# A change to a kernel

A Trainium2 kernel in Tile for eight cores. Each change is traced through the code before it is run; then its result is given, and at the end why.

## The inputs

From the reference program:

~~~python
kernel_name = 'mk_conv_preact_d1_conv_nchw128_6e3da5'
_drawn_inputs = setup_float32
def setup_float32(seed: int = 0):
    np.random.seed(seed)
    _w = jnp.asarray
    def _rec_inputs():
        import jax
        import jax.numpy as jnp
        _gk = jax.random.key(0)
        x = 7.22e-05 + 1 * jax.random.normal(jax.random.fold_in(_gk, 1), (16, 128, 64, 64), jnp.float32)
        return x
    x = _rec_inputs()
    def _L0_conv_setup():
        import jax, jax.numpy as jnp
        import numpy as np
        from jax import lax
        HIDDEN = 128
        def skew(x):
            B, C, H, W = x.shape
            Ws = W + H - 1
            rows = jnp.arange(H)[:, None]
            cols = jnp.arange(Ws)[None, :]
            src = cols - rows
            valid = (src >= 0) & (src < W)
            idx = jnp.clip(src, 0, W - 1)[None, None]
            g = jnp.take_along_axis(x, jnp.broadcast_to(idx, (B, C, H, Ws)), axis=3)
            return jnp.where(valid[None, None], g, jnp.zeros((), x.dtype))
        def unskew(y, W):
            B, C, H, Ws = y.shape
            idx = (jnp.arange(W)[None, :] + jnp.arange(H)[:, None])[None, None]
            return jnp.take_along_axis(y, jnp.broadcast_to(idx, (B, C, H, W)), axis=3)
        key = jax.random.key(0)
        k1, k2, k3 = jax.random.split(key, 3)
        C = HIDDEN
        x = jax.random.normal(k1, (16, C, 64, 64), dtype=jnp.float32)
        w_is = jax.random.normal(k2, (4 * C, C), dtype=jnp.float32) * (1.0 / np.sqrt(C))
        b_is = jnp.zeros((4 * C,), dtype=jnp.float32)
        w_ss = jax.random.normal(k3, (4 * C, C, 2), dtype=jnp.float32) * (1.0 / np.sqrt(2 * C))
        b_ss = jnp.zeros((4 * C,), dtype=jnp.float32)
        return {'x': x, 'w_is': w_is, 'b_is': b_is, 'w_ss': w_ss, 'b_ss': b_ss}
    _L0_conv_all = _L0_conv_setup()
    _L0_conv_in = {k: v for k, v in _L0_conv_all.items() if k in ('w_is', 'b_is', 'w_ss', 'b_ss', )}
    del _L0_conv_all
    return {
        "x": x,
        "L0_conv_w_is": _L0_conv_in["w_is"],
        "L0_conv_b_is": _L0_conv_in["b_is"],
        "L0_conv_w_ss": _L0_conv_in["w_ss"],
        "L0_conv_b_ss": _L0_conv_in["b_ss"],
    }
def setup_float32(seed=0):
    import zlib
    import numpy as np
    out = dict(_drawn_inputs(seed))
    spreads = {'L0_conv_b_is': (0.0, 0.1), 'L0_conv_b_ss': (0.0, 0.1)}
    factors = {}
    for name, (base, spread) in spreads.items():
        noise = np.random.default_rng([zlib.crc32(name.encode()), seed]).standard_normal(out[name].shape)
        drawn = base * np.exp(spread * noise) if base else spread * noise
        out[name] = jnp.asarray(drawn.astype(out[name].dtype))
    for name, factor in factors.items():
        out[name] = (out[name] * factor).astype(out[name].dtype)
    return out
def setup_inputs():
    return {k: jnp.asarray(v).astype(jnp.bfloat16) for k, v in setup_float32(0).items()}
~~~

## The kernel

This version passes the check below.

~~~python
import ml_dtypes
import numpy as np
from concourse import mybir
from concourse.libnrt import PhysicalAddress, logical_to_physical_core_id
from concourse.kernels.custom_comms.operand import get_peer_info
BF = mybir.dt.bfloat16
F32 = mybir.dt.float32
ACTF = mybir.ActivationFunctionType
ALU = mybir.AluOpType
EPS = 1e-5
SL = 66
H = 64
W = 64
NT = H + W - 1
CHUNKS = [(0, 16), (16, 32), (32, 48), (48, 56), (56, 62), (62, 64)]
def input_shard_spec():
    return {"x": (("core_a", "core_b", "hbm"), None, None, None)}
def kernel(tc, ins, outs):
    nc = tc.nc
    x = ins["x"]
    w_is, b_is = ins["L0_conv_w_is"], ins["L0_conv_b_is"]
    w_ss, b_ss = ins["L0_conv_w_ss"], ins["L0_conv_b_ss"]
    out = outs[0]
    NB = x.shape[0]
    ident_np = np.eye(128, dtype=np.float32).astype(ml_dtypes.bfloat16)
    ind_np = np.zeros((128, 4, 128), np.float32)
    for k in range(8):
        ind_np[k, k % 4, :] = 1.0
    ind_np = ind_np.reshape(128, 512).astype(ml_dtypes.bfloat16)
    gavg_np = np.kron(np.eye(32), np.full((4, 4), 0.25)).astype(np.float32)
    ident_d = nc.inline_tensor(ident_np, name="ident_c")
    ind_d = nc.inline_tensor(ind_np, name="ind_c")
    gavg_d = nc.inline_tensor(gavg_np, name="gavg_c")
    nch = len(CHUNKS)
    with (
        tc.sbuf_pool(name="const", bufs=1) as cp,
        tc.sbuf_pool(name="work", bufs=2) as wp,
        tc.psum_pool(name="psum", bufs=1) as pp,
    ):
        ident = cp.tile([128, 128], BF, name="ident")
        ind = cp.tile([128, 4, 128], BF, name="ind")
        gavg = cp.tile([128, 128], F32, name="gavg")
        brow = cp.tile([128, 128], BF, name="brow")
        wis_r = cp.tile([128, 4, 128], BF, name="wis_r")
        wss_r = cp.tile([128, 4, 256], BF, name="wss_r")
        wisT = cp.tile([128, 512], BF, name="wisT")
        w0T = cp.tile([128, 512], BF, name="w0T")
        w1T = cp.tile([128, 512], BF, name="w1T")
        xr = [cp.tile([128, H * W], BF, name=f"xr{b}") for b in range(NB)]
        xn = [cp.tile([128, H * W], BF, name=f"xn{b}") for b in range(NB)]
        hist = [cp.tile([128, NT * SL], BF, name=f"hist{b}") for b in range(NB)]
        sA = [cp.tile([128, 128], F32, name=f"sA{b}") for b in range(NB)]
        sB = [cp.tile([128, 128], F32, name=f"sB{b}") for b in range(NB)]
        sC = [cp.tile([128, 128], F32, name=f"sC{b}") for b in range(NB)]
        hp = cp.tile([128, 64], BF, name="hp")
        cpad = cp.tile([128, 64], F32, name="cpad")
        ost = [cp.tile([128, NB, (r1 - r0) * W], BF, name=f"ost{k}") for k, (r0, r1) in enumerate(CHUNKS)]
        recv = [cp.tile([128, 7 * NB, (r1 - r0) * W], BF, name=f"recv{k}") for k, (r0, r1) in enumerate(CHUNKS)]
        nc.scalar.dma_start(out=wss_r[:], in_=w_ss[:, :, :].rearrange("(g o) i k -> o g (i k)", g=4))
        nc.scalar.dma_start(out=ident[:], in_=ident_d[:, :])
        nc.scalar.dma_start(out=wis_r[:], in_=w_is[:, :].rearrange("(g o) i -> o g i", g=4))
        nc.vector.memset(brow[:], 0.0)
        nc.scalar.dma_start(out=brow[0:4, :], in_=b_is[:].rearrange("(g o) -> g o", g=4))
        nc.scalar.dma_start(out=brow[4:8, :], in_=b_ss[:].rearrange("(g o) -> g o", g=4))
        nc.scalar.dma_start(out=ind[:], in_=ind_d[:, :].rearrange("p (g n) -> p g n", g=4))
        nc.scalar.dma_start(out=gavg[:], in_=gavg_d[:, :])
        NQ = 4
        for b in range(NB):
            xv = x[b].rearrange("c h w -> c (h w)")
            for q in range(NQ):
                s = slice(q * 4096 // NQ, (q + 1) * 4096 // NQ)
                nc.sync.dma_start(out=xr[b][:, s], in_=xv[:, s])
        for b in range(NB):
            nc.gpsimd.memset(sA[b][:], 0.0)
            nc.gpsimd.memset(sC[b][:], 0.0)
            nc.gpsimd.memset(hist[b][:].rearrange("p (t s) -> p t s", s=SL)[:, :, 0:1], 0.0)
        def transposes(dst, src):
            pt = pp.tile([128, 512], BF, name="pt", tag="pt")
            for g in range(4):
                nc.tensor.transpose(pt[:, g * 128:(g + 1) * 128], src(g), ident[:])
            nc.vector.tensor_copy(dst[:], pt[:])
        wss_v = wss_r[:].rearrange("p g (i k) -> p g i k", k=2)
        transposes(w0T, lambda g: wss_v[:, g, :, 0])
        transposes(w1T, lambda g: wss_v[:, g, :, 1])
        transposes(wisT, lambda g: wis_r[:, g, :])
        I32 = mybir.dt.int32
        m2 = cp.tile([128, 2, NB], F32, name="m2")
        for b in range(NB):
            st = cp.tile([128, 8, 6], F32, name=f"st{b}")
            for q in range(8):
                nc.vector.bn_stats(out=st[:, q, :], in_=xr[b][:, q * 512:(q + 1) * 512])
            mv = cp.tile([128, 2], F32, name=f"mv{b}")
            nc.vector.bn_aggr(out=mv[:], in_=st[:])
            nc.vector.tensor_copy(m2[:, 0, b:b + 1], mv[:, 0:1])
            nc.vector.scalar_tensor_tensor(out=m2[:, 1, b:b + 1], in0=mv[:, 0:1], scalar=mv[:, 0:1], in1=mv[:, 1:2], op0=ALU.mult, op1=ALU.add)
        pg = pp.tile([128, 2, NB], F32, name="pg", tag="pg")
        nc.tensor.matmul(pg[:], lhsT=gavg[:], rhs=m2[:], start=True, stop=True)
        gm = cp.tile([128, 2, NB], F32, name="gm")
        nc.vector.tensor_copy(gm[:], pg[:])
        sq = cp.tile([128, NB], F32, name="sq")
        var = cp.tile([128, NB], F32, name="var")
        nc.vector.tensor_tensor(out=sq[:], in0=gm[:, 0, :], in1=gm[:, 0, :], op=ALU.mult)
        nc.vector.scalar_tensor_tensor(out=var[:], in0=gm[:, 1, :], scalar=EPS, in1=sq[:], op0=ALU.add, op1=ALU.subtract)
        nc.vector.tensor_scalar(out=var[:], in0=var[:], scalar1=EPS, scalar2=None, op0=ALU.max)
        seed = cp.tile([128, NB], I32, name="seed")
        nc.vector.tensor_single_scalar(out=seed[:], in_=var[:].bitcast(I32), scalar=1, op=ALU.logical_shift_right)
        nc.vector.tensor_scalar(out=seed[:], in0=seed[:], scalar1=-1.0, scalar2=1597463007.0, op0=ALU.mult, op1=ALU.add)
        y = seed[:].bitcast(F32)
        for it in range(4):
            yy = cp.tile([128, NB], F32, name=f"yy{it}")
            yn = cp.tile([128, NB], F32, name=f"yn{it}")
            nc.vector.tensor_tensor(out=yy[:], in0=y, in1=y, op=ALU.mult)
            nc.vector.scalar_tensor_tensor(out=yy[:], in0=yy[:], scalar=-0.5, in1=var[:], op0=ALU.mult, op1=ALU.mult)
            nc.vector.scalar_tensor_tensor(out=yn[:], in0=yy[:], scalar=1.5, in1=y, op0=ALU.add, op1=ALU.mult)
            y = yn[:]
        for b in range(NB):
            for q in range(4):
                s = slice(q * 1024, (q + 1) * 1024)
                nc.vector.tensor_scalar(out=xn[b][:, s], in0=xr[b][:, s], scalar1=gm[:, 0, b:b + 1], scalar2=y[:, b:b + 1], op0=ALU.subtract, op1=ALU.mult)
        GF, GG, GI, GO = 0, 1, 2, 3
        SRC = {GF: 1, GG: 3, GI: 2, GO: 0}
        def wslice(wT, g):
            s = SRC[g]
            return wT[:, s * 128:(s + 1) * 128]
        def indg(g, n):
            return ind[:, SRC[g], 0:n]
        def pad_step(t):
            ps = pp.tile([128, 4], F32, name="pps", tag="pps")
            nc.tensor.matmul(ps[:], lhsT=brow[:], rhs=ind[:, :, 0], start=True, stop=True)
            if t > 0:
                for g in range(4):
                    s = slice(g * 128, (g + 1) * 128)
                    nc.tensor.matmul(ps[:, g:g + 1], lhsT=w1T[:, s], rhs=hp[:, t - 1:t], start=False, stop=False, skip_group_check=True)
                    nc.tensor.matmul(ps[:, g:g + 1], lhsT=w0T[:, s], rhs=hp[:, t - 1:t], start=False, stop=True, skip_group_check=True)
            gt = wp.tile([128, 4], F32, name="pgt", tag="pgt")
            nc.scalar.activation(gt[:, 0:3], ps[:, 0:3], ACTF.Sigmoid)
            nc.scalar.activation(gt[:, 3:4], ps[:, 3:4], ACTF.Tanh)
            u = wp.tile([128, 2], F32, name="pu", tag="pu")
            nc.gpsimd.tensor_tensor(out=u[:, 0:1], in0=gt[:, 2:3], in1=gt[:, 3:4], op=ALU.mult)
            if t > 0:
                nc.gpsimd.tensor_tensor(out=u[:, 1:2], in0=gt[:, 1:2], in1=cpad[:, t - 1:t], op=ALU.mult)
                nc.gpsimd.tensor_tensor(out=cpad[:, t:t + 1], in0=u[:, 0:1], in1=u[:, 1:2], op=ALU.add)
            else:
                nc.gpsimd.tensor_copy(cpad[:, t:t + 1], u[:, 0:1])
            th = wp.tile([128, 1], F32, name="pth", tag="pth")
            nc.scalar.activation(th[:], cpad[:, t:t + 1], ACTF.Tanh)
            nc.gpsimd.tensor_tensor(out=hp[:, t:t + 1], in0=gt[:, 0:1], in1=th[:], op=ALU.mult)
            for b in range(NB):
                nc.gpsimd.tensor_copy(hist[b][:, t * SL + t + 2:t * SL + t + 3], hp[:, t:t + 1])
                nc.gpsimd.tensor_copy(sC[b][:, 2 * (t + 1) + 1:2 * (t + 1) + 2], cpad[:, t:t + 1])
        def rows(t):
            return max(0, t - 63), min(63, t)
        blocks = []
        t = 0
        while t < NT:
            k = 1
            while t + k < NT:
                ra, rb = max(0, t - 63), min(63, t + k)
                if (k + 1) * (rb - ra + 1) > 128 or k + 1 > 4:
                    break
                k += 1
            blocks.append((t, k))
            t += k
        block_of = {}
        for i, (t0, k) in enumerate(blocks):
            for j in range(k):
                block_of[t0 + j] = (i, j)
        bank = {}
        def prefill(b, i):
            t0, k = blocks[i]
            ra, rb = max(0, t0 - 63), min(63, t0 + k - 1)
            n = rb - ra + 1
            ps = pp.tile([128, 4, k, n], F32, name=f"ps{b}", tag=f"ps{b}", bufs=2)
            bank[b] = bank.get(b, {})
            bank[b][i] = (ps, ra)
            kn = k * n
            for gi, g in enumerate((GF, GG, GI, GO)):
                nc.tensor.matmul(ps[:, gi].rearrange("p k n -> p (k n)"), lhsT=brow[:], rhs=indg(g, kn), start=(gi == 0), stop=False, skip_group_check=True)
            for gi, g in enumerate((GF, GG, GI, GO)):
                rhs = xdiag(b, t0, k, ra, n)
                nc.tensor.matmul(ps[:, gi], lhsT=wslice(wisT, g), rhs=rhs, start=False, stop=True, skip_group_check=True)
        def xdiag(b, t0, k, ra, n):
            import concourse.bass as bass
            base = xn[b][:, t0 + 63 * ra:t0 + 63 * ra + 1]
            a = base.ap
            return bass.AP(tensor=base.tensor, offset=base.offset, ap=[list(a[0]), [1, k], [63, n]])
        def step(b, t):
            i, j = block_of[t]
            ps, ra = bank[b][i]
            r0, r1 = rows(t)
            n = r1 - r0 + 1
            o = r0 - ra
            if t > 0:
                hb = hist[b][:, (t - 1) * SL:t * SL]
                for gi, g in enumerate((GF, GG, GI, GO)):
                    dst = ps[:, gi, j, o:o + n]
                    nc.tensor.matmul(dst, lhsT=wslice(w1T, g), rhs=hb[:, r0 + 1:r1 + 2], start=False, stop=False, skip_group_check=True)
                    nc.tensor.matmul(dst, lhsT=wslice(w0T, g), rhs=hb[:, r0:r1 + 1], start=False, stop=True, skip_group_check=True)
            A2 = sA[b][:].rearrange("p (n j) -> p n j", j=2)
            B2 = sB[b][:].rearrange("p (n j) -> p n j", j=2)
            C2 = sC[b][:].rearrange("p (n j) -> p n j", j=2)
            rs = slice(r0, r1 + 1)
            ft = wp.tile([128, 64], F32, name=f"f{b}", tag=f"f{b}")
            ot = wp.tile([128, 64], BF, name=f"o{b}", tag=f"o{b}")
            tt = wp.tile([128, 64], BF, name=f"t{b}", tag=f"t{b}")
            nc.scalar.activation(ft[:, 0:n], ps[:, 0, j, o:o + n], ACTF.Sigmoid)
            nc.vector.tensor_tensor(out=B2[:, rs, 1], in0=ft[:, 0:n], in1=C2[:, rs, 1], op=ALU.mult)
            nc.scalar.activation(B2[:, rs, 0], ps[:, 1, j, o:o + n], ACTF.Tanh)
            nc.scalar.activation(A2[:, rs, 1], ps[:, 2, j, o:o + n], ACTF.Sigmoid)
            nc.scalar.activation(ot[:, 0:n], ps[:, 3, j, o:o + n], ACTF.Sigmoid)
            sl = slice(2 * r0, 2 * r1 + 2)
            nc.vector.tensor_tensor_scan(out=sC[b][:, sl], data0=sA[b][:, sl], data1=sB[b][:, sl], initial=0.0, op0=ALU.mult, op1=ALU.add)
            nc.scalar.activation(tt[:, 0:n], C2[:, rs, 1], ACTF.Tanh)
            nc.vector.tensor_tensor(out=hist[b][:, t * SL + r0 + 1:t * SL + r1 + 2], in0=ot[:, 0:n], in1=tt[:, 0:n], op=ALU.mult)
        def hist_rows(b, r0, nr):
            import concourse.bass as bass
            st = r0 * SL + r0 + 1
            base = hist[b][:, st:st + 1]
            return bass.AP(tensor=base.tensor, offset=base.offset, ap=[list(base.ap[0]), [SL + 1, nr], [SL, W]])
        cc_cm = tc.collective(replica_groups=[list(range(8))], shared_outs=[r[:] for r in recv], sems=nch)
        with cc_cm as cc:
            cc.wait_entry_barrier(synchronizes=[r[:] for r in recv])
            def finish_chunk(k):
                r0, r1 = CHUNKS[k]
                nr = r1 - r0
                for b in range(NB):
                    nc.gpsimd.tensor_tensor(
                        out=ost[k][:, b, :].rearrange("p (r w) -> p r w", w=W),
                        in0=xr[b][:, r0 * W:r1 * W].rearrange("p (r w) -> p r w", w=W),
                        in1=hist_rows(b, r0, nr), op=ALU.add)
                ov = out[:, :, r0:r1, :].rearrange("n c h w -> c n (h w)")
                nc.sync.dma_start(out=ov[:, 0:NB, :], in_=ost[k][:])
                for arm in tc.SwitchCoreId([mybir.EngineType.Pool, mybir.EngineType.SP], n=512):
                    rank = arm.logical % 8
                    if rank == 0:
                        cc.wait_inc(cc.sems[k], 3 * 16 + 4 * 8, acquire=[recv[k][:]])
                        nc.sync.dma_start(out=ov[:, NB:, :], in_=recv[k][:])
                    else:
                        tgt = logical_to_physical_core_id(arm.logical - rank, arm.node_id_4)
                        pa = PhysicalAddress.from_phys(tgt, node_id=arm.node_id_4)
                        peer = get_peer_info(arm.pa, pa)
                        cc.remote_dma(recv[k][:, (rank - 1) * NB:rank * NB, :], ost[k][:], remote_sem=cc.sems[k],
                                      pid=peer.peer_pid, routing_id=peer.peer_routing_id, dma_engine_mask=peer.peer_dma_mask)
            for t in range(NT):
                if t < 63:
                    pad_step(t)
                for b in range(NB):
                    i, j = block_of[t]
                    if t == 0:
                        prefill(b, 0)
                    if j == 0 and i + 1 < len(blocks):
                        prefill(b, i + 1)
                    step(b, t)
                for k, (r0, r1) in enumerate(CHUNKS):
                    if t == r1 - 1 + 63:
                        finish_chunk(k)
~~~

## The check

Each version is built for the chip and then run in the instruction-level simulator with its race detector on. The run must end, and the outputs must be finite and agree with the reference within bounds. A version can fail by a data race, a semaphore race, a deadlock, NaN or inf, wrong values, a read of memory that it has not written, or a refusal by the build. The simulator fills memory that was never written with NaN and refuses most reads of bytes that still belong to an earlier tile. Tile gives a tile its slot at its first write; tiles of one tag take their slots in the order in which the code first writes them, while other ready work may be reordered; a deadlock over slots is found when the kernel is built.

## Change 1, to the kernel above

~~~diff
--- before.py
+++ after.py
@@ -1,3 +1,4 @@
+import concourse.bass as bass
 import ml_dtypes
 import numpy as np
 from concourse import mybir
@@ -9,10 +10,13 @@
 ALU = mybir.AluOpType
 EPS = 1e-5
 SL = 66
+P = 64
+XS = 66
+XM = 3
 H = 64
 W = 64
 NT = H + W - 1
-CHUNKS = [(0, 16), (16, 32), (32, 48), (48, 56), (56, 62), (62, 64)]
+CHUNKS = [(0, 8), (8, 16), (16, 24), (24, 32), (32, 40), (40, 48), (48, 56), (56, 60), (60, 64)]
 def input_shard_spec():
     return {"x": (("core_a", "core_b", "hbm"), None, None, None)}
 def kernel(tc, ins, outs):
@@ -47,14 +51,11 @@
         w0T = cp.tile([128, 512], BF, name="w0T")
         w1T = cp.tile([128, 512], BF, name="w1T")
         xr = [cp.tile([128, H * W], BF, name=f"xr{b}") for b in range(NB)]
-        xn = [cp.tile([128, H * W], BF, name=f"xn{b}") for b in range(NB)]
+        xn = [cp.tile([128, (H + 2 * XM) * XS], BF, name=f"xn{b}") for b in range(NB)]
         hist = [cp.tile([128, NT * SL], BF, name=f"hist{b}") for b in range(NB)]
-        sA = [cp.tile([128, 128], F32, name=f"sA{b}") for b in range(NB)]
-        sB = [cp.tile([128, 128], F32, name=f"sB{b}") for b in range(NB)]
-        sC = [cp.tile([128, 128], F32, name=f"sC{b}") for b in range(NB)]
-        hp = cp.tile([128, 64], BF, name="hp")
-        cpad = cp.tile([128, 64], F32, name="cpad")
-        ost = [cp.tile([128, NB, (r1 - r0) * W], BF, name=f"ost{k}") for k, (r0, r1) in enumerate(CHUNKS)]
+        sA = [cp.tile([128, 2 * SL], F32, name=f"sA{b}") for b in range(NB)]
+        sB = [cp.tile([128, 2 * SL], F32, name=f"sB{b}") for b in range(NB)]
+        sC = [pp.tile([128, 2 * SL], F32, name=f"sC{b}", tag=f"sC{b}") for b in range(NB)]
         recv = [cp.tile([128, 7 * NB, (r1 - r0) * W], BF, name=f"recv{k}") for k, (r0, r1) in enumerate(CHUNKS)]
         nc.scalar.dma_start(out=wss_r[:], in_=w_ss[:, :, :].rearrange("(g o) i k -> o g (i k)", g=4))
         nc.scalar.dma_start(out=ident[:], in_=ident_d[:, :])
@@ -71,9 +72,16 @@
                 s = slice(q * 4096 // NQ, (q + 1) * 4096 // NQ)
                 nc.sync.dma_start(out=xr[b][:, s], in_=xv[:, s])
         for b in range(NB):
-            nc.gpsimd.memset(sA[b][:], 0.0)
-            nc.gpsimd.memset(sC[b][:], 0.0)
-            nc.gpsimd.memset(hist[b][:].rearrange("p (t s) -> p t s", s=SL)[:, :, 0:1], 0.0)
+            nc.vector.memset(sC[b][:], 0.0)
+            nc.gpsimd.memset(sA[b][:, 0:2 * P + 2], 0.0)
+            nc.gpsimd.memset(sA[b][:, 2 * P + 2:2 * P + 4], 1.0)
+            nc.gpsimd.memset(sB[b][:, 2 * P + 2:2 * P + 4], 0.0)
+            base = hist[b][:, P - 2:P - 1]
+            nc.gpsimd.memset(bass.AP(tensor=base.tensor, offset=base.offset, ap=[list(base.ap[0]), [SL - 1, 63]]), 0.0)
+            xv3 = xn[b][:].rearrange("p (r s) -> p r s", s=XS)
+            nc.gpsimd.memset(xv3[:, 0:XM, :], 0.0)
+            nc.gpsimd.memset(xv3[:, XM + H:, :], 0.0)
+            nc.gpsimd.memset(xv3[:, XM:XM + H, 0:2], 0.0)
         def transposes(dst, src):
             pt = pp.tile([128, 512], BF, name="pt", tag="pt")
             for g in range(4):
@@ -113,10 +121,13 @@
             nc.vector.scalar_tensor_tensor(out=yy[:], in0=yy[:], scalar=-0.5, in1=var[:], op0=ALU.mult, op1=ALU.mult)
             nc.vector.scalar_tensor_tensor(out=yn[:], in0=yy[:], scalar=1.5, in1=y, op0=ALU.add, op1=ALU.mult)
             y = yn[:]
-        for b in range(NB):
-            for q in range(4):
-                s = slice(q * 1024, (q + 1) * 1024)
-                nc.vector.tensor_scalar(out=xn[b][:, s], in0=xr[b][:, s], scalar1=gm[:, 0, b:b + 1], scalar2=y[:, b:b + 1], op0=ALU.subtract, op1=ALU.mult)
+        NR = 8
+        for q in range(0, H, NR):
+            for b in range(NB):
+                eng = nc.vector if q == 0 else nc.gpsimd
+                xv3 = xn[b][:].rearrange("p (r s) -> p r s", s=XS)
+                eng.tensor_scalar(out=xv3[:, XM + q:XM + q + NR, 2:2 + W], in0=xr[b][:, q * W:(q + NR) * W].rearrange("p (r w) -> p r w", w=W),
+                                  scalar1=gm[:, 0, b:b + 1], scalar2=y[:, b:b + 1], op0=ALU.subtract, op1=ALU.mult)
         GF, GG, GI, GO = 0, 1, 2, 3
         SRC = {GF: 1, GG: 3, GI: 2, GO: 0}
         def wslice(wT, g):
@@ -124,112 +135,110 @@
             return wT[:, s * 128:(s + 1) * 128]
         def indg(g, n):
             return ind[:, SRC[g], 0:n]
-        def pad_step(t):
-            ps = pp.tile([128, 4], F32, name="pps", tag="pps")
-            nc.tensor.matmul(ps[:], lhsT=brow[:], rhs=ind[:, :, 0], start=True, stop=True)
-            if t > 0:
-                for g in range(4):
-                    s = slice(g * 128, (g + 1) * 128)
-                    nc.tensor.matmul(ps[:, g:g + 1], lhsT=w1T[:, s], rhs=hp[:, t - 1:t], start=False, stop=False, skip_group_check=True)
-                    nc.tensor.matmul(ps[:, g:g + 1], lhsT=w0T[:, s], rhs=hp[:, t - 1:t], start=False, stop=True, skip_group_check=True)
-            gt = wp.tile([128, 4], F32, name="pgt", tag="pgt")
-            nc.scalar.activation(gt[:, 0:3], ps[:, 0:3], ACTF.Sigmoid)
-            nc.scalar.activation(gt[:, 3:4], ps[:, 3:4], ACTF.Tanh)
-            u = wp.tile([128, 2], F32, name="pu", tag="pu")
-            nc.gpsimd.tensor_tensor(out=u[:, 0:1], in0=gt[:, 2:3], in1=gt[:, 3:4], op=ALU.mult)
-            if t > 0:
-                nc.gpsimd.tensor_tensor(out=u[:, 1:2], in0=gt[:, 1:2], in1=cpad[:, t - 1:t], op=ALU.mult)
-                nc.gpsimd.tensor_tensor(out=cpad[:, t:t + 1], in0=u[:, 0:1], in1=u[:, 1:2], op=ALU.add)
-            else:
-                nc.gpsimd.tensor_copy(cpad[:, t:t + 1], u[:, 0:1])
-            th = wp.tile([128, 1], F32, name="pth", tag="pth")
-            nc.scalar.activation(th[:], cpad[:, t:t + 1], ACTF.Tanh)
-            nc.gpsimd.tensor_tensor(out=hp[:, t:t + 1], in0=gt[:, 0:1], in1=th[:], op=ALU.mult)
-            for b in range(NB):
-                nc.gpsimd.tensor_copy(hist[b][:, t * SL + t + 2:t * SL + t + 3], hp[:, t:t + 1])
-                nc.gpsimd.tensor_copy(sC[b][:, 2 * (t + 1) + 1:2 * (t + 1) + 2], cpad[:, t:t + 1])
-        def rows(t):
-            return max(0, t - 63), min(63, t)
+        def cols(t):
+            return (P - 1 - t, P) if t < 63 else (P - 64, P - 1 - (t - 63))
+        def dup(t):
+            return 1 if t < 62 else 0
         blocks = []
         t = 0
         while t < NT:
             k = 1
-            while t + k < NT:
-                ra, rb = max(0, t - 63), min(63, t + k)
-                if (k + 1) * (rb - ra + 1) > 128 or k + 1 > 4:
+            while t + k < NT and k < 4:
+                lo = min(cols(u)[0] for u in range(t, t + k + 1))
+                hi = max(cols(u)[1] + dup(u) for u in range(t, t + k + 1))
+                if (k + 1) * (hi - lo + 1) > 128:
                     break
                 k += 1
-            blocks.append((t, k))
+            lo = min(cols(u)[0] for u in range(t, t + k))
+            hi = max(cols(u)[1] + dup(u) for u in range(t, t + k))
+            blocks.append((t, k, lo, hi - lo + 1))
             t += k
         block_of = {}
-        for i, (t0, k) in enumerate(blocks):
+        for i, (t0, k, lo, n) in enumerate(blocks):
             for j in range(k):
                 block_of[t0 + j] = (i, j)
-        bank = {}
+        bank = [dict() for _ in range(NB)]
+        def xdiag(b, t0, k, lo, n):
+            st = (XM + lo - P + t0 + 1) * XS + 2 + P - 1 - lo
+            base = xn[b][:, st:st + 1]
+            return bass.AP(tensor=base.tensor, offset=base.offset, ap=[list(base.ap[0]), [XS, k], [XS - 1, n]])
         def prefill(b, i):
-            t0, k = blocks[i]
-            ra, rb = max(0, t0 - 63), min(63, t0 + k - 1)
-            n = rb - ra + 1
+            t0, k, lo, n = blocks[i]
             ps = pp.tile([128, 4, k, n], F32, name=f"ps{b}", tag=f"ps{b}", bufs=2)
-            bank[b] = bank.get(b, {})
-            bank[b][i] = (ps, ra)
-            kn = k * n
+            bank[b][i] = (ps, lo)
             for gi, g in enumerate((GF, GG, GI, GO)):
-                nc.tensor.matmul(ps[:, gi].rearrange("p k n -> p (k n)"), lhsT=brow[:], rhs=indg(g, kn), start=(gi == 0), stop=False, skip_group_check=True)
+                nc.tensor.matmul(ps[:, gi].rearrange("p k n -> p (k n)"), lhsT=brow[:], rhs=indg(g, k * n), start=(gi == 0), stop=False, skip_group_check=True)
+                yield
             for gi, g in enumerate((GF, GG, GI, GO)):
-                rhs = xdiag(b, t0, k, ra, n)
-                nc.tensor.matmul(ps[:, gi], lhsT=wslice(wisT, g), rhs=rhs, start=False, stop=True, skip_group_check=True)
-        def xdiag(b, t0, k, ra, n):
-            import concourse.bass as bass
-            base = xn[b][:, t0 + 63 * ra:t0 + 63 * ra + 1]
-            a = base.ap
-            return bass.AP(tensor=base.tensor, offset=base.offset, ap=[list(a[0]), [1, k], [63, n]])
-        def step(b, t):
+                nc.tensor.matmul(ps[:, gi], lhsT=wslice(wisT, g), rhs=xdiag(b, t0, k, lo, n), start=False, stop=True, skip_group_check=True)
+                yield
+        live = {}
+        def mm(b, t):
             i, j = block_of[t]
-            ps, ra = bank[b][i]
-            r0, r1 = rows(t)
-            n = r1 - r0 + 1
-            o = r0 - ra
-            if t > 0:
-                hb = hist[b][:, (t - 1) * SL:t * SL]
-                for gi, g in enumerate((GF, GG, GI, GO)):
-                    dst = ps[:, gi, j, o:o + n]
-                    nc.tensor.matmul(dst, lhsT=wslice(w1T, g), rhs=hb[:, r0 + 1:r1 + 2], start=False, stop=False, skip_group_check=True)
-                    nc.tensor.matmul(dst, lhsT=wslice(w0T, g), rhs=hb[:, r0:r1 + 1], start=False, stop=True, skip_group_check=True)
-            A2 = sA[b][:].rearrange("p (n j) -> p n j", j=2)
-            B2 = sB[b][:].rearrange("p (n j) -> p n j", j=2)
-            C2 = sC[b][:].rearrange("p (n j) -> p n j", j=2)
-            rs = slice(r0, r1 + 1)
-            ft = wp.tile([128, 64], F32, name=f"f{b}", tag=f"f{b}")
-            ot = wp.tile([128, 64], BF, name=f"o{b}", tag=f"o{b}")
-            tt = wp.tile([128, 64], BF, name=f"t{b}", tag=f"t{b}")
+            ps, lo = bank[b][i]
+            a, z = cols(t)
+            n = z - a + 1
+            o = a - lo
+            live[b] = (ps, j, o, a, n, t)
+            if t == 0:
+                return
+            hb = hist[b][:, (t - 1) * SL:t * SL]
+            for gi, g in enumerate((GF, GG, GI, GO)):
+                dst = ps[:, gi, j, o:o + n]
+                nc.tensor.matmul(dst, lhsT=wslice(w1T, g), rhs=hb[:, a + 1:z + 2], start=False, stop=False, skip_group_check=True)
+                nc.tensor.matmul(dst, lhsT=wslice(w0T, g), rhs=hb[:, a:z + 1], start=False, stop=True, skip_group_check=True)
+            if dup(t):
+                dst = ps[:, 3, j, o + n:o + n + 1]
+                nc.tensor.matmul(dst, lhsT=wslice(w1T, GO), rhs=hb[:, P + 1:P + 2], start=False, stop=False, skip_group_check=True)
+                nc.tensor.matmul(dst, lhsT=wslice(w0T, GO), rhs=hb[:, P + 1:P + 2], start=False, stop=True, skip_group_check=True)
+        A2 = [sA[b][:].rearrange("p (n j) -> p n j", j=2) for b in range(NB)]
+        B2 = [sB[b][:].rearrange("p (n j) -> p n j", j=2) for b in range(NB)]
+        C2 = [sC[b][:].rearrange("p (n j) -> p n j", j=2) for b in range(NB)]
+        tl = {}
+        def act_f(b):
+            ps, j, o, a, n, t = live[b]
+            ft = wp.tile([128, 66], F32, name=f"f{b}", tag=f"f{b}")
             nc.scalar.activation(ft[:, 0:n], ps[:, 0, j, o:o + n], ACTF.Sigmoid)
-            nc.vector.tensor_tensor(out=B2[:, rs, 1], in0=ft[:, 0:n], in1=C2[:, rs, 1], op=ALU.mult)
-            nc.scalar.activation(B2[:, rs, 0], ps[:, 1, j, o:o + n], ACTF.Tanh)
-            nc.scalar.activation(A2[:, rs, 1], ps[:, 2, j, o:o + n], ACTF.Sigmoid)
-            nc.scalar.activation(ot[:, 0:n], ps[:, 3, j, o:o + n], ACTF.Sigmoid)
-            sl = slice(2 * r0, 2 * r1 + 2)
+            nc.vector.tensor_tensor(out=B2[b][:, a:a + n, 1], in0=ft[:, 0:n], in1=C2[b][:, a + 1:a + n + 1, 1], op=ALU.mult)
+        def act_g(b):
+            ps, j, o, a, n, t = live[b]
+            nc.scalar.activation(B2[b][:, a:a + n, 0], ps[:, 1, j, o:o + n], ACTF.Tanh)
+        def act_i(b):
+            ps, j, o, a, n, t = live[b]
+            nc.scalar.activation(A2[b][:, a:a + n, 1], ps[:, 2, j, o:o + n], ACTF.Sigmoid)
+        def scan(b):
+            ps, j, o, a, n, t = live[b]
+            sl = slice(2 * a, 2 * (a + n + dup(t)))
             nc.vector.tensor_tensor_scan(out=sC[b][:, sl], data0=sA[b][:, sl], data1=sB[b][:, sl], initial=0.0, op0=ALU.mult, op1=ALU.add)
-            nc.scalar.activation(tt[:, 0:n], C2[:, rs, 1], ACTF.Tanh)
-            nc.vector.tensor_tensor(out=hist[b][:, t * SL + r0 + 1:t * SL + r1 + 2], in0=ot[:, 0:n], in1=tt[:, 0:n], op=ALU.mult)
+        def act_o(b):
+            ps, j, o, a, n, t = live[b]
+            ot = wp.tile([128, 66], BF, name=f"o{b}", tag=f"o{b}")
+            tl[b] = ot
+            nc.scalar.activation(ot[:, 0:n + dup(t)], ps[:, 3, j, o:o + n + dup(t)], ACTF.Sigmoid)
+        def act_t(b):
+            ps, j, o, a, n, t = live[b]
+            m = n + dup(t)
+            tt = wp.tile([128, 66], BF, name=f"t{b}", tag=f"t{b}")
+            nc.scalar.activation(tt[:, 0:m], C2[b][:, a:a + m, 1], ACTF.Tanh)
+            nc.vector.tensor_tensor(out=hist[b][:, t * SL + a:t * SL + a + m], in0=tl[b][:, 0:m], in1=tt[:, 0:m], op=ALU.mult)
         def hist_rows(b, r0, nr):
-            import concourse.bass as bass
-            st = r0 * SL + r0 + 1
+            st = r0 * SL + P - 1
             base = hist[b][:, st:st + 1]
-            return bass.AP(tensor=base.tensor, offset=base.offset, ap=[list(base.ap[0]), [SL + 1, nr], [SL, W]])
+            return bass.AP(tensor=base.tensor, offset=base.offset, ap=[list(base.ap[0]), [SL, nr], [SL - 1, W]])
         cc_cm = tc.collective(replica_groups=[list(range(8))], shared_outs=[r[:] for r in recv], sems=nch)
         with cc_cm as cc:
             cc.wait_entry_barrier(synchronizes=[r[:] for r in recv])
             def finish_chunk(k):
                 r0, r1 = CHUNKS[k]
                 nr = r1 - r0
+                ost = wp.tile([128, NB, nr * W], BF, name=f"ost{nr}", tag=f"ost{nr}")
                 for b in range(NB):
                     nc.gpsimd.tensor_tensor(
-                        out=ost[k][:, b, :].rearrange("p (r w) -> p r w", w=W),
+                        out=ost[:, b, :].rearrange("p (r w) -> p r w", w=W),
                         in0=xr[b][:, r0 * W:r1 * W].rearrange("p (r w) -> p r w", w=W),
                         in1=hist_rows(b, r0, nr), op=ALU.add)
                 ov = out[:, :, r0:r1, :].rearrange("n c h w -> c n (h w)")
-                nc.sync.dma_start(out=ov[:, 0:NB, :], in_=ost[k][:])
+                nc.sync.dma_start(out=ov[:, 0:NB, :], in_=ost[:])
                 for arm in tc.SwitchCoreId([mybir.EngineType.Pool, mybir.EngineType.SP], n=512):
                     rank = arm.logical % 8
                     if rank == 0:
@@ -239,18 +248,40 @@
                         tgt = logical_to_physical_core_id(arm.logical - rank, arm.node_id_4)
                         pa = PhysicalAddress.from_phys(tgt, node_id=arm.node_id_4)
                         peer = get_peer_info(arm.pa, pa)
-                        cc.remote_dma(recv[k][:, (rank - 1) * NB:rank * NB, :], ost[k][:], remote_sem=cc.sems[k],
+                        cc.remote_dma(recv[k][:, (rank - 1) * NB:rank * NB, :], ost[:], remote_sem=cc.sems[k],
                                       pid=peer.peer_pid, routing_id=peer.peer_routing_id, dma_engine_mask=peer.peer_dma_mask)
-            for t in range(NT):
-                if t < 63:
-                    pad_step(t)
+            pieces = [[], []]
+            def advance(b, t):
+                i, j = block_of[t]
+                k = blocks[i][1]
+                if j == 0 and i + 1 < len(blocks):
+                    pieces[b] = prefill(b, i + 1)
+                if i + 1 < len(blocks):
+                    cnt = 8 if j == k - 1 else -(-8 // k)
+                    for _ in range(cnt):
+                        next(pieces[b], None)
+            eng = mybir.EngineType
+            with tc.manual_schedule(engines={eng.PE, eng.Activation, eng.DVE}):
                 for b in range(NB):
-                    i, j = block_of[t]
-                    if t == 0:
-                        prefill(b, 0)
-                    if j == 0 and i + 1 < len(blocks):
-                        prefill(b, i + 1)
-                    step(b, t)
-                for k, (r0, r1) in enumerate(CHUNKS):
-                    if t == r1 - 1 + 63:
-                        finish_chunk(k)
+                    for _ in prefill(b, 0):
+                        pass
+                for t in range(NT):
+                    mm(0, t)
+                    advance(0, t)
+                    act_f(0)
+                    act_g(0)
+                    act_i(0)
+                    act_o(0)
+                    scan(0)
+                    mm(1, t)
+                    advance(1, t)
+                    act_f(1)
+                    act_g(1)
+                    act_t(0)
+                    act_i(1)
+                    scan(1)
+                    act_o(1)
+                    act_t(1)
+                    for k, (r0, r1) in enumerate(CHUNKS):
+                        if t == r1 - 1 + 63:
+                            finish_chunk(k)
~~~

### Trace

1. The hunks in order.
- Constants: `bass` import, `P=64`, `XS=66`, `XM=3`, and nine `CHUNKS` instead of six (so `sems=nch` is 9).
- Tiles: `xn` becomes 70x66. `sA`/`sB` become 132 fp32. `sC` moves to PSUM under tags `sC0`, `sC1`. `hp`, `cpad` and the constant `ost` go.
- Memsets: `sC`, `sA`, the tail of `sB`, a diagonal of `hist`, and the borders of `xn`.
- Normalisation: 8-row pieces, the first on `nc.vector`, the rest on `nc.gpsimd`.
- `pad_step` goes. `cols` and `dup` are new; `blocks`, `xdiag` and `prefill` (now a generator) are changed; `step` is split into `mm`, `act_*` and `scan`.
- `hist_rows` and `finish_chunk`: new strides, and `ost` from `wp` with two slots per tag.
- The main loop sits under `manual_schedule` for PE, Activation and DVE.

2. Space. NB is 16/8 = 2. PSUM tags at one bank each: `pt` 1, `pg` 1, `sC0` and `sC1` 2 (528 bytes each), `ps0` 2, `ps1` 2. The sum is 8 of 8 banks. `pps` is gone, so it fits exactly. In SBUF, `xn` grows by about 2 KiB, while `ost` falls from 16384 bytes to 2x2048 + 2x1024 = 6144. The total shrinks.

3. New coordinates. `hist_rows` starts at `r0*SL + P - 1` with steps `[SL, nr]`, `[SL - 1, W]`. Pixel (r, w) is therefore at time r+w, slot 63-w. At time t, slot p means w = 63-p, r = t-63+p. `cols(0)` = (63, 64), `cols(30)` = (33, 64), `cols(62)` = (1, 64), `cols(63)` = (0, 63), `cols(126)` = (0, 0). Slot 64 is w = -1, the pad for row t+1, formerly done by `pad_step`. The largest address read is 126*66+0 = 8316, below 8382.

4. Does `mm` read the right neighbours? The same row one step earlier has slot p+1; the row above has slot p. The code uses `w1T` with `hb[:, a + 1:z + 2]` and `w0T` with `hb[:, a:z + 1]`, which matches. Row 0 needs a zero at time t-1, slot 63-t. The memset starts at 62 with step 65 and count 63: entry i is time i, slot 62-i, so t=1 reads slot 62 of time 0, and t=63 reads slot 0 of time 62. Both are zeroed. At t=64, slot 0 of time 63 is row 0's real value, which is correct.

5. Who writes slot 65, read by the pad at p=64? At t=0, n=2 and `dup`=1, so `act_t` writes slots 63..65. For t up to 61 `dup` is 1, so t=62 finds slot 65 of time 61 written. At t=63 the top read is slot 64 of time 62, written because z=64 there. For t=64 the top read is slot 63 of time 63. No unwritten slot is read.

6. Is slot 65 a true copy? Its output gate gets both weight products from `hb[:, P + 1:P + 2]`. Slots 64 and 65 are equal at t-1, so that equals the pad's own sum. Its cell value comes from the scan: `sA` columns 130 and 131 are 1.0 and `sB` columns 130 and 131 are 0.0, so the state of slot 64 passes through twice unchanged. The slice ends at 2(a+n+1) = 132, the tile's end. The copy holds.

7. Cell state. `act_f` reads `C2[b][:, a + 1:a + n + 1, 1]`. At t=0 that is slots 64 and 65, zero from `nc.vector.memset`. At t=1 it is 63..65, all written by the scan of t=0. At t=63 it is 1..64, written at t=62. Even columns of `sA` stay 0, so each pair gives i*g + f*c without leakage. `sB` columns 2a..2(a+n)-1 are written each step before the scan.

8. `sC` in PSUM: legal operands? The multiply has one SBUF and one PSUM input, and the scan has two SBUF inputs with a 4-byte PSUM output. The Trainium skill's PSUM page allows at most one PSUM tensor input per VectorE instruction and 4-byte writes. No gpsimd line touches `sC` any more. Could ACT's tanh read collide with a DVE access in that bank? The tanh of step t feeds `hist`, which feeds `mm` at t+1, then the sigmoid, then the next DVE access of `sC`. That chain orders each pair.

9. Blocks and `xdiag`. The first block is (0, 4, 60, 6). Its start row is 3+60-64+1 = 0 and column 2+63-60 = 5: r = -3, w = 3, in the zeroed top border. Slots 64 and 65 map to columns 1 and 0, zeroed in all rows. At t=61 k stays 1 because 2*65 = 130. From t=63, k=2, n=64: 4*2*64*4 = 2048 bytes, one bank. For a late block the largest row is 62+k, at most 66, stored row 69 of 70. The `ind` width needed is k*n, at most 128. Everything is in bounds and written.

10. Accumulation. `start=(gi == 0)` clears the bank's bits, later bias matmuls overwrite clear columns, and the rest add. The extra `dup` matmuls use `start=False` on column o+n, which the block's hi includes through `dup(u)`. Prefill pieces go to the other `ps{b}` bank, so the clear cannot hit live sums.

11. Generator progress. There are 8 pieces; with k=4, `cnt` is 2, 2, 2, then 8; with k=3, 3, 3, 8; with k=1, 8. `bank[b][i+1]` exists before `mm` of that block. Slot reuse: block i+1 takes the slot of block i-1, whose last reader, `act_o` at t-1, precedes the `hist` write that `mm(b,t)` already awaited. No circular wait.

12. Fixed order on three engines. ACT: f0 g0 i0 o0 f1 g1 t0 i1 o1 t1. DVE: mult0, scan0, mult1, hist0, scan1, hist1. scan0 needs i0, t0 needs scan0, hist0 needs o0 and t0, scan1 needs i1; each is earlier in its queue or does not depend on a later one. `mm(1,t)` needs hist1 of t-1. There is no cycle.

13. Normalisation on gpsimd: SBUF operands, fp32 pointer scalars, and disjoint rows from the border memsets. `y` and `gm` are complete by then. Legal.

14. `ost` reuse. Chunk 2 rewrites chunk 0's slot, while `nc.sync.dma_start` and `cc.remote_dma` read it. Formerly each `ost[k]` was written once. Is the local read of `remote_dma` ordered with the rewrite? Slot release depends on all accessors, and the source is passed as a tile operand, `ost[:]`; the helper's own completion tracking is not printed. Rank 0 waits for peers, but no peer waits on rank 0 within chunks, so no loop arises. The receive count 3*16 + 4*8 is per chunk semaphore with seven senders, unchanged.

15. `finish_chunk` fires at t = r1+62, when row r1-1 has reached w=63: 70, 78, ..., 122, 126. Both row sizes, 8 and 4, have separate tags. The nine ranges cover 0..64.

16. Weighing. Index arithmetic, pads, banks and order all close. The riskiest new access is the second write of an `ost` slot after `remote_dma`; it rests on the tile-tracked source `ost[:]`. Next is the exact 8-bank fill, which `pps`'s removal closes. The forecast is a pass, with residual doubt over the remote read's tracking and over switch blocks inside `manual_schedule`.

Verdict before the run: it passes the check (chance of passing: 77 in 100).

### Result

The version passed the check.

## Why change 1 passed

A near version was refused by the build:

~~~text
ValueError: Not enough space for pool "work" with 2.375 kb per partition, max_allocated=0 in MemoryType.SB. There was 2.0625 kb per partition left
Pool allocated at kernel.py:49
~~~

From that version to this one:

~~~diff
--- before.py
+++ after.py
@@ -17,5 +17,5 @@
 W = 64
 NT = H + W - 1
-CHUNKS = [(0, 16), (16, 32), (32, 48), (48, 56), (56, 62), (62, 64)]
+CHUNKS = [(0, 8), (8, 16), (16, 24), (24, 32), (32, 40), (40, 48), (48, 56), (56, 60), (60, 64)]
 def input_shard_spec():
     return {"x": (("core_a", "core_b", "hbm"), None, None, None)}
@@ -57,5 +57,4 @@
         sB = [cp.tile([128, 2 * SL], F32, name=f"sB{b}") for b in range(NB)]
         sC = [pp.tile([128, 2 * SL], F32, name=f"sC{b}", tag=f"sC{b}") for b in range(NB)]
-        ost = [cp.tile([128, NB, (r1 - r0) * W], BF, name=f"ost{k}") for k, (r0, r1) in enumerate(CHUNKS)]
         recv = [cp.tile([128, 7 * NB, (r1 - r0) * W], BF, name=f"recv{k}") for k, (r0, r1) in enumerate(CHUNKS)]
         nc.scalar.dma_start(out=wss_r[:], in_=w_ss[:, :, :].rearrange("(g o) i k -> o g (i k)", g=4))
@@ -233,11 +232,12 @@
                 r0, r1 = CHUNKS[k]
                 nr = r1 - r0
+                ost = wp.tile([128, NB, nr * W], BF, name=f"ost{nr}", tag=f"ost{nr}")
                 for b in range(NB):
                     nc.gpsimd.tensor_tensor(
-                        out=ost[k][:, b, :].rearrange("p (r w) -> p r w", w=W),
+                        out=ost[:, b, :].rearrange("p (r w) -> p r w", w=W),
                         in0=xr[b][:, r0 * W:r1 * W].rearrange("p (r w) -> p r w", w=W),
                         in1=hist_rows(b, r0, nr), op=ALU.add)
                 ov = out[:, :, r0:r1, :].rearrange("n c h w -> c n (h w)")
-                nc.sync.dma_start(out=ov[:, 0:NB, :], in_=ost[k][:])
+                nc.sync.dma_start(out=ov[:, 0:NB, :], in_=ost[:])
                 for arm in tc.SwitchCoreId([mybir.EngineType.Pool, mybir.EngineType.SP], n=512):
                     rank = arm.logical % 8
@@ -249,5 +249,5 @@
                         pa = PhysicalAddress.from_phys(tgt, node_id=arm.node_id_4)
                         peer = get_peer_info(arm.pa, pa)
-                        cc.remote_dma(recv[k][:, (rank - 1) * NB:rank * NB, :], ost[k][:], remote_sem=cc.sems[k],
+                        cc.remote_dma(recv[k][:, (rank - 1) * NB:rank * NB, :], ost[:], remote_sem=cc.sems[k],
                                       pid=peer.peer_pid, routing_id=peer.peer_routing_id, dma_engine_mask=peer.peer_dma_mask)
             pieces = [[], []]
~~~

The easiest place to break was SBUF space. The near version still held one constant `ost` tile per chunk: 64 rows x 64 columns x `NB` 2 x 2 bytes is 16384 bytes.

Its `work` pool held `f{b}`, `o{b}` and `t{b}`. Their 66-wide rows pad to 288, 160 and 160 bytes (32-byte padding inferred, it matches the message). 608 x 2 batches x 2 slots is 2432 bytes, the message's 2.375 kb. Only 2.0625 kb, 2112 bytes, remained: 320 short. The message decides the case by a plain capacity rule.

Deleting the constant `ost` leaves 2112 + 16384 = 18496 bytes. `ost = wp.tile([128, NB, nr * W], BF, name=f"ost{nr}", tag=f"ost{nr}")` then costs two slots per row size: 2 x 2048 + 2 x 1024 = 6144. `work` needs 8576 and fits.

The move needs the new `CHUNKS` too. With row sizes 16, 8, 6 and 2, two slots per tag would cost 16384 again and miss by the same 320 (not run).

The original kernel's larger constant `ost` fitted beside the smaller `xn[b]`.

Sharing slots makes chunk 2 rewrite chunk 0's bytes. The read by `cc.remote_dma(..., ost[:], ...)` must end first; the simulator reported no race, and the chip was not run.

The trace in hindsight. The forecast was right. Step 2 decided it: `ost` does fall from 16384 to 6144 bytes and PSUM does fill 8 of 8 banks. It never added the `work` pool against what was left, so it did not show how close the limit was.

Step 9 is false in "At t=61 k stays 1 because 2*65 = 130". Run by hand, the blocks reach (60, 2), with slots 2 to 65 and 2 x 64 = 128, so 61 is its second member. The one-step block is t=62, where adding 63 spans slots 0 to 64.

Two smaller slips changed nothing. Step 7's "Even columns of `sA` stay 0" holds only up to slot 64, since column 130 is 1.0, as step 6 says. Step 13's "disjoint rows from the border memsets" is false for `xv3[:, XM:XM + H, 0:2]`: it covers the same rows as the normalised data and is disjoint from it in columns, 0 and 1 against 2 to 65.

Step 14 rested on the completion tracking of `remote_dma`, which is not printed. The pass settles that doubt, and the one over switch arms inside `manual_schedule`, for the simulator.

To carry over. When a change enlarges constant tiles in a nearly full SBUF and moves staging tiles into a rotating pool, add up both pools in bytes with slots per tag: rotation saves space only on a tag that more chunks share than it has slots.
